# A change to a kernel

A Trainium2 kernel in raw Bass. Each change is traced through the code before it is run; then its result is given, and at the end why.

## The inputs

From the reference program:

~~~python
kernel_name = 'mk_seq_postln_d2_jaxref_r8_29ec37'
~~~

The reference program's inputs, by name, type and shape:

~~~text
L0_attn_resid_pre: float32 [8, 256, 128]
L0_attn_W_Q: float32 [16, 128, 64]
L0_attn_b_Q: float32 [16, 64]
L0_attn_W_K: float32 [16, 128, 64]
L0_attn_b_K: float32 [16, 64]
L0_attn_W_V: float32 [16, 128, 64]
L0_attn_b_V: float32 [16, 64]
L0_attn_W_O: float32 [16, 64, 128]
L0_attn_b_O: float32 [128]
L0_attn_ln1_w: float32 [128]
L0_attn_ln1_b: float32 [128]
L0_attn_ln2_w: float32 [128]
L0_attn_ln2_b: float32 [128]
L0_ffn_Wr: float32 [128, 16]
L0_ffn_br: float32 [16]
L0_ffn_W1: float32 [16, 128, 256]
L0_ffn_b1: float32 [16, 256]
L0_ffn_W2: float32 [16, 256, 128]
L0_ffn_b2: float32 [16, 128]
L1_attn_W1: float32 [1, 128]
L1_attn_b1: float32 [128]
L1_attn_W2: float32 [256, 128]
L1_ffn_wqkv: float32 [2, 128, 1536]
L1_ffn_q_scale: float32 [2, 64]
L1_ffn_k_scale: float32 [2, 64]
L1_ffn_wo: float32 [2, 512, 128]
L1_ffn_ln_g: float32 [2, 128]
L1_ffn_ln_b: float32 [2, 128]
L1_ffn_w1: float32 [2, 128, 682]
L1_ffn_b1: float32 [2, 682]
L1_ffn_w2: float32 [2, 341, 128]
L1_ffn_b2: float32 [2, 128]
~~~

## The kernel

This version passes the check below. Parts that the changes do not touch are left out, as marked.

~~~python
import concourse.bass as bass
from concourse import mybir
from contextlib import ExitStack
F32 = mybir.dt.float32
BF16 = mybir.dt.bfloat16
I32 = mybir.dt.int32
ALU = mybir.AluOpType
ACT = mybir.ActivationFunctionType
AX = mybir.AxisListType
P = 128
D = 128
B, S = 8, 256
TB = S // P
NT = B * TB
CH = 4
NC = NT // CH
EPS = 1e-5
H0, DH = 16, 64
# ... lines 19 to 21 left out
NE, HE = 16, 256
# ... lines 23 to 27 left out
TURN_BANKS, UP_BANKS, DOWN_BANKS = (0, 1, 6), (2, 3), (4, 5, 7)
WROW = HE + KE
LAYERS, H1, WIN = 2, 8, 64
INNER = H1 * DH
PAIRS1 = H1 // 2
# ... lines 33 to 42 left out
def build_program(nc, A, out):
    with ExitStack() as ctx:
        def sb(name, shape, dt=F32):
            return ctx.enter_context(nc.sbuf_tensor(name, shape, dt))
        def sem(name):
            return ctx.enter_context(nc.semaphore(name))
# ... lines 49 to 51 left out
        ident = sb("ident", [P, P])
# ... lines 53 to 83 left out
        qks = sb("qks", [P, 2, LAYERS, DH])
        rot = sb("rot", [P, LAYERS, 4, TB, DH])
        stream = sb("stream", [P, 3 * NT, D])
# ... lines 87 to 90 left out
        big = sb("big", [P, SLOTS * S])
# ... lines 92 to 99 left out
        def carve(which, dims, dt=F32):
# ... lines 101 to 109 left out
        def from_scratch(*dims):
            return carve(1, dims)
        xT = sb("xT", [P, NT * P])
# ... lines 113 to 116 left out
        rstd = sb("rstd", [P, 4, CH])
        x_in = [sem(f"x_in{c}") for c in range(NC)]
        w_in = sem("w_in")
        rows_zero = sem("rows_zero")
        rows_in = [sem(f"rows_in{i}") for i in range(2)]
        qkv_in, wo_in, bias_in = sem("qkv_in"), sem("wo_in"), sem("bias_in")
        const_ready = sem("const_ready")
        vec_ps = sem("vec_ps")
        vec_ready = sem("vec_ready")
        VEC_TURNED = 1
        bo_ps = sem("bo_ps")
        phase_done = sem("phase_done")
        xt_done = sem("xt_done")
        START_BANKS = (4, 5, 7, 4)
        def apart(eng):
            eng.wait_ge(const_ready, 1)
# ... lines 133 to 139 left out
        rows_var, rows_rstd, a_xn, a_tr = (sem(n) for n in ("rows_var", "rows_rstd", "a_xn", "a_tr"))
        xn = x3
        bv_wide = acc[:, 0:PAIRS0, :]
        bv_ready = sem("bv_ready")
        bo_ready = sem("bo_ready")
# ... lines 145 to 156 left out
        outside_dve, outside_pe = sem("outside_dve"), sem("outside_pe")
        XSUM, VDIAG, VOUT, TURNED = 1, 2, 3, 4
        VTOT, VPROJ, TURN = 1, 2, 3
        nb = [from_scratch(4) for i in range(2)]
# ... lines 161 to 163 left out
        d_fill = sem("d_fill")
        xd = nc.dram_tensor("routed_in", (NE * EROWS, D), F32, kind="Internal").ap()
        xd_fill = xd.rearrange("(g p r) d -> p g (r d)", g=SLOTS, p=P)
        staged = [sem(f"b_staged{i}") for i in range(4)]
        (b_zero, b_qk, b_qksb, b_v, b_vsb, b_s, b_nb, b_e, b_r, b_p, b_t0, b_t1, b_pt0, b_pt1, b_z, b_zsb) = (
            sem(f"b_{n}") for n in ("zero", "qk", "qksb", "v", "vsb", "s", "nb", "e", "r", "p", "t0", "t1",
# ... lines 170 to 174 left out
        def later(count):
            return not isinstance(count, int) or count > 0
# ... lines 177 to 200 left out
        (c_x0, c_o, c_mid, c_u, c_var, c_rstd, c_x1, c_xtps, c_xt, c_lg, c_sub, c_exp,
         c_acc) = (sem(f"c_{n}") for n in (
# ... lines 203 to 239 left out
        x_tile = [sem(f"x_tile{i}") for i in range(XB)]
        o_tile = [sem(f"o_tile{i}") for i in range(3)]
# ... lines 242 to 250 left out
        (d_w1s, d_tiles, d_w, d_b1, d_route, d_rank, d_sent, d_tr, d_xT, d_up, d_g, d_down, d_out) = (
            sem(f"d_{n}") for n in ("w1s", "tiles", "w", "b1", "route", "rank", "sent", "tr", "xT", "up", "g", "down", "out"))
        got_in = [sem(f"got{b}") for b in range(6)]
        at[0] = 0
        def two(make, *dims):
            return [make(*dims) for _ in range(2)]
        rn = two(from_big, TB)
        nrm = two(from_big, TB, D)
        xnT = [from_big(2 * S) for _ in range(4)]
        rel = two(from_big, TB * S)
        zb = two(from_big, S)
        az = two(from_big, S)
        sp = two(from_big, S)
        x2_at = at[0]
        x2 = [from_big(TB, D) for _ in range(B)]
        OUT0_BANK = 1
        (e_var, e_rstd, e_nrm, e_xnps, e_xn, e_sim, e_rel, e_ctr, e_log, e_sp,
         e_o, e_y, e_yvar, e_yrstd) = (sem(f"e_{n}") for n in (
             "var", "rstd", "nrm", "xnps", "xn", "sim", "rel", "ctr", "log",
             "sp", "o", "y", "yvar", "yrstd"))
        def batch_live(b):
            return 0 <= b < B
        def run_batches(batch, last):
            for b in range(-2, last + 1):
                batch(b)
        at[0], at[1] = 0, 0
        qkT1 = two(from_big, 2, PAIRS1, S)
        at[0] = x2_at
        v1_odd = from_big(TB, INNER)
        vmid = two(from_big, INNER)
        sq1 = two(from_big, INNER)
        t1 = two(from_big, INNER)
        t2 = two(from_big, INNER)
        assert at[0] <= GOT_AT
        at[0] = GOT_AT
        qk_first = from_big(2 * INNER)
# ... lines 287 to 302 stand in the diff
        h2T = from_scratch(S)
# ... lines 304 to 317 stand in the diff
            return not isinstance(m, int) or 0 <= m < UNITS
        QK_BANK = (4, 6, 3, 5)
        V_BANK = (4, 5)
        TURN_QK = ((4, 2), (6, 7))
        SCORES = ((0, 1), (2, 3), (0, 1), (2, 3))
        TURN_P = ((7, 6), (1, 0))
        Z_BANK = (7, 5)
        OUT_BANK, SHIFT_BANK, NORMED_BANK, FFN_BANK = 5, 2, 4, 6
        HIDDEN = ((1, 0), (3, 7))
        RANK = (1, 0, 3, 2)
        def x_bank(m):
            return bank((3, 4)[m] if m < 2 else 1)
        def scores_both(a):
            lo, hi = SCORES[a]
            return psum[:, lo:hi + 1, 0:S]
# ... lines 333 to 336 left out
        def rotated(m, i):
            return f_rot, m * 4 + i + 1, m
        def projected_v(m, t):
            return f_v[t], m + 1, m
        def turned(m, half_):
            return f_trs, m * 4 + 2 * half_ + 2, m
        def scored(m, a):
            return f_e, m * 4 + RANK[a] + 1, m
        def turned_p(m, half_, r):
            return (f_pt0, f_pt1)[r], m * 2 + half_ + 1, m
        def summed(m, half_):
            return f_zsb, m * 2 + half_ + 1, m
# ... lines 349 to 354 left out
        ENDS_AFTER = {UNITS - 1: (0,), UNITS: (1,), UNITS + 1: (2,), UNITS + 2: (3,), UNITS + 3: (4,)}
        def turned_probs(half_, r):
            return bank(TURN_P[half_][r]).rearrange("p (b n) -> p b n", n=DH)
        def turned_probs_half(half_, r):
            return pt1[half_].rearrange("p a h t n -> p (a h t) n")[:, :, r * DH:(r + 1) * DH]
        spare = w_qkv0[:, :, :].rearrange("p a n -> p (a n)")
        wqkv1s = (wqkv1[:, :], spare[:, 0:3 * INNER])
# ... lines 362 to 387 left out
        out_sem = sem("out_sem")
# ... lines 389 to 391 left out
        def _(sp_):
# ... lines 393 to 401 left out
            for j, name in enumerate("QKV"):
                for h in range(2):
                    o = j * P + h * DH
                    sp_.dma_start(w_qkv0[:, :, o:o + DH],
                                  A[f"L0_attn_W_{name}"].rearrange("(a two) d k -> two d a k", two=2)[h]).then_inc(qkv_in, 16)
# ... lines 407 to 413 left out
            def stage(b, a, g, s):
# ... lines 415 to 418 left out
                sp_.dma_start(xst[s][:], xT[:, bass.ds(b * S, S)]).then_inc(staged[s], 16)
                fill(g)
            def fill(g):
                sp_.dma_start(xd_fill[:, bass.ds(g, 1), :].rearrange("p a n -> p (a n)"), zfill[:]).then_inc(d_fill, 16)
# ... lines 423 to 425 left out
            def rows(r, n, src, w=P):
                sp_.dma_start(vrows[1][r:r + n, 0:w], src).then_inc(rows_in[1], 16)
# ... lines 428 to 435 left out
            def load(dst, src):
                sp_.dma_start(dst, src).then_inc(w_in, 16)
# ... lines 438 to 446 left out
            for j, name in enumerate(("q", "k")):
                load(qks[:, j], A[f"L1_ffn_{name}_scale"].rearrange("a b -> (a b)").partition_broadcast(P)
                     .rearrange("p (a b) -> p a b", a=LAYERS))
            layer1_load(load, 0, ("qk", "v", "o", "f1", "f2"))
            for g in range(4):
                fill(g)
            with sp_.Fori(1, B) as b:
                with sp_.Fori(0, PAIRS0 // 4) as pp:
                    for r in range(4):
                        stage(b, pp * 4 + r, b * PAIRS0 + pp * 4 + r, r)
# ... lines 457 to 465 left out
            layer1_load(second, 1, ("qk", "v", "o", "f1", "f2"))
            sp_.wait_ge(layer_in, 7 * 16)
            for ready in (f_wqk, f_wv, f_wwo, f_wf1, f_wf2):
                sp_.sem_inc(ready, UNITS)
# ... lines 470 to 472 left out
            def fetch(j):
# ... lines 474 to 476 left out
                sp_.dma_start(xtile[j % XB], xd[bass.ds(row, P), :]).then_inc(x_tile[j % XB], 16)
            def put(j, n):
                sp_.wait_ge(d_out, j + n)
                sp_.dma_start(od[j * P:(j + n) * P, :].rearrange("(t p) d -> p t d", p=P),
                              otile[:, j % 6:j % 6 + n, :]).then_inc(o_tile[j // 2 % 3], 16)
            for j in range(TILES + XB):
                if j < TILES:
                    fetch(j)
# ... lines 485 to 490 stand in the diff
                sp_.dma_start(outc[:, o:o + n, :], x5[:, o:o + n, :]).then_inc(out_sem, 16)
            sp_.wait_ge(out_sem, 16 * len(ENDS))
        @block.gpsimd
        def _(pool):
            def row_rstd(c):
                pool.wait_ge(rows_var, c + 1)
                pool.tensor_tensor(rstd[:, c, :], ve[:, c, :], mhalf[:, 0:CH], ALU.pow).then_inc(rows_rstd, 1)
            pool.memset(ident[:], 0.0)
# ... lines 499 to 502 left out
            pool.affine_select(out=ident[:], in_=ident[:], compare_op=ALU.not_equal, fill=1.0, base=0,
# ... lines 504 to 516 left out
            pool.affine_select(out=batch_rows[:], in_=batch_rows[:], compare_op=ALU.is_ge, fill=0.0, base=0,
                               pattern=[[-H0, B]], channel_multiplier=1)
# ... lines 519 to 522 left out
            pool.affine_select(out=band[:], in_=band[:], compare_op=ALU.is_ge, fill=NEG, base=WIN,
                               pattern=[[0, TB], [1, P]], channel_multiplier=-1)
            pool.affine_select(out=batch_rows[:], in_=batch_rows[:], compare_op=ALU.is_ge, fill=0.0, base=H0 - 1,
                               pattern=[[H0, B]], channel_multiplier=-1)
# ... lines 527 to 530 left out
            pool.memset(band[0:WIN, 1, WIN:P], 0.0)
            pool.affine_select(out=lower[:], in_=lower[:], compare_op=ALU.is_ge, fill=0.0, base=-1,
                               pattern=[[1, P]], channel_multiplier=-1)
            pool.tensor_copy(identb[:], ident[:])
# ... lines 535 to 551 left out
            def normalise(g, s, t):
# ... lines 553 to 555 left out
                pool.tensor_tensor(y, y, rs[s][:, t, :].unsqueeze(2).to_broadcast([P, 2, n]), ALU.mult).then_inc(b_p, 1)
# ... lines 557 to 576 left out
            def ln_rstd(c, which):
                k = 2 * (c % 2) + which
                pool.tensor_tensor(rstd[:, k, :], ve[:, k, :], mhalf[:, 0:CH], ALU.pow).then_inc(c_rstd, 1)
            def residual(c):
                pool.wait_ge(c_mid, c + 1)
                pool.tensor_tensor(uC[c % 2], mid[c % 2], x0[:, c * CH:(c + 1) * CH, :], ALU.add).then_inc(c_u, 1)
# ... lines 583 to 613 left out
            def first_weights(j):
# ... lines 615 to 617 left out
                pool.tensor_copy(w1s[j % 3], w1all[:, bass.ds(expert, 1), :].rearrange("p a n -> p (a n)")
# ... lines 619 to 627 left out
            def gather(b):
                for t in range(b * TB, (b + 1) * TB):
                    for k in range(2):
                        pool.indirect_dma_start(out=got[k][t], out_offset=None, in_=od,
                                                in_offset=bass.IndirectOffsetOnAxis(ap=backi[:, k, t:t + 1], axis=0)
                                                ).then_inc(got_in[b % 6], 16)
            def norm_rstd(b):
                pool.wait_ge(e_var, b + 1)
                pool.tensor_tensor(rstd[:, b % 2, :], ve[:, b % 2, :], mhalf[:, 0:2 * TB], ALU.pow).then_inc(e_rstd, 1)
            def end_rstd(b):
                pool.wait_ge(e_yvar, b + 1)
                pool.tensor_tensor(rstd[:, 2 + b % 2, 0:TB], ve[:, 2 + b % 2, 0:TB], mhalf[:, 0:TB],
                                   ALU.pow).then_inc(e_yrstd, 1)
            def batch(b):
                if batch_live(b): norm_rstd(b)
# ... lines 643 to 656 stand in the diff
                j, t = 1 - i // 2, i % 2
                if later(m * 2 - 2):
                    pool.wait_ge(f_tr, m * 2 - 2)
                pool.wait_ge(f_rot, m * 4 + i + 1)
                pool.tensor_tensor(qk[m % 2][t][:, j * INNER:(j + 1) * INNER], t1[i % 2], t2[i % 2],
                                   ALU.add).then_inc(f_add, 1)
            def inverse_norm(m, j):
# ... lines 664 to 681 stand in the diff
                pool.wait_ge(f_var, m + 1)
                pool.tensor_tensor(rstd[:, 0, 0:TB], ve[:, 0, 0:TB], mhalf[:, 0:TB], ALU.pow).then_inc(f_rstd, 1)
            def normalise1(m, a):
                if not live(m):
                    return
# ... lines 687 to 719 stand in the diff
                                   ALU.pow).then_inc(rows_rstd, 1)
            def last_rstds():
# ... lines 722 to 736 stand in the diff
        def _(act):
            act.wait_ge(vec_ps, 1)
            act.activation(vec[:, 0:R_B1], bank(6)[:, 0:R_B1], ACT.Copy)
            act.drain()
            act.activation(w_qkv0[:, :, 3 * P], vec[:, R_BQ:R_BQ + PAIRS0], ACT.Copy, scale=DH ** -0.5)
            act.activation(w_qkv0[:, :, 3 * P + 1], vec[:, R_BK:R_BK + PAIRS0], ACT.Copy)
            act.activation(bv_wide, vec[:, R_BV:R_BV + PAIRS0].unsqueeze(2).to_broadcast([P, PAIRS0, P]),
                           ACT.Copy).then_inc(bv_ready, 1)
            act.drain()
            for c in range(NC):
                act.wait_ge(a_tr, c + 1)
                act.activation(xT[:, c * CH * P:(c + 1) * CH * P], bank(START_BANKS[c]), ACT.Identity,
                               scale=vec[:, R_LN1W:R_LN1W + 1], bias=vec[:, R_LN1B:R_LN1B + 1]).then_inc(xt_done, 1)
            def qk_out(g, r):
# ... lines 751 to 753 left out
                if later(g - 1):
                    act.wait_ge(b_s, g - 1)
                act.activation(qT[s][:], bank(6)[:, 0:S], ACT.Identity, bias=w[:, 3 * P:3 * P + 1],
                               scale=DH ** -0.5)
                act.activation(kT[s][:], bank(6)[:, S:2 * S], ACT.Identity,
                               bias=w[:, 3 * P + 1:3 * P + 2]).then_inc(b_qksb, 1)
            def expo(g, s, t):
                act.wait_ge(b_nb, g + 1)
                if later(g - 1):
                    act.wait_ge(b_t1, g - 1)
                for h in range(2):
                    last = act.activation(pr[s][:, t, h, :], scores_of(s)[:, h, t * S:(t + 1) * S], ACT.Exp,
                                          bias=nb[s][:, 2 * t + h:2 * t + h + 1],
                                          accum_out=sm[s][:, 2 * t + h:2 * t + h + 1])
                last.then_inc(b_e, 1)
            def probs_out(g):
                act.wait_ge(b_t0, g + 1)
                if later(g):
# ... lines 772 to 784 left out
            def turned_out_x1(c):
                act.wait_ge(c_xtps, c + 1)
                act.activation(xT[:, c * CH * P:(c + 1) * CH * P], bank(4 + c % 2), ACT.Copy).then_inc(c_xt, 1)
            def doubled(c):
                act.wait_ge(c_x1, c + 1)
                act.activation(base[:, c * CH:(c + 1) * CH, :].rearrange("p t d -> p (t d)"),
                               acc[:, c * CH:(c + 1) * CH, :].rearrange("p t d -> p (t d)"), ACT.Copy,
                               scale=2.0).then_inc(c_acc, 1)
# ... lines 793 to 810 left out
            def gelu(j):
# ... lines 812 to 814 left out
                for kt in range(KE):
                    last = act.activation(gE[j % 3][:, kt, :], bank(UP_BANKS[j % 2])[:, kt * P:(kt + 1) * P], ACT.Gelu,
                                          bias=w1s[j % 3][:, HE + kt:HE + kt + 1])
                last.then_inc(d_g, 1)
# ... lines 819 to 833 left out
            def counter_out(b):
# ... lines 835 to 844 left out
                act.activation(a, a, ACT.Ln, bias=onecol[:]).then_inc(e_log, 1)
# ... lines 846 to 849 left out
            def shift_in(m):
# ... lines 851 to 853 left out
                act.wait_ge(f_xT, m + 1)
                if later(m - 2):
                    act.wait_ge(f_vps[0], m - 2)
                act.activation(hT[s][0:64, :], x_bank(m)[0:64, 0:S], ACT.Copy)
                act.activation(hT[s][64:P, 1:S], x_bank(m)[64:P, 0:S - 1], ACT.Copy).then_inc(f_hT, 1)
            def square(m, i):
                if not live(m):
                    return
                act.wait_ge(f_qk, m * 4 + i + 1)
                if later(m * 4 + i - 1):
                    act.wait_ge(f_rot, m * 4 + i - 1)
                act.activation(sq1[i % 2], bank(QK_BANK[i]), ACT.Square).then_inc(f_sq, 1)
            def value_out(m, t):
# ... lines 867 to 869 left out
                if later(m * 2 - 2):
                    act.wait_ge(f_z, m * 2 - 2)
                act.activation(v1[m % 2][:, t, :], bank(V_BANK[t]), ACT.Copy).then_inc(f_v[t], 1)
            def turned_out(m, half_):
                if not live(m):
                    return
                act.wait_ge(f_tr, m * 2 + half_ + 1)
                if later(m * 4 - 4):
                    act.wait_ge(f_s, m * 4 - 4)
                for u in range(2):
                    act.activation(qkT1[m % 2][:, :, 2 * half_:2 * half_ + 2, u * P:(u + 1) * P],
                                   bank(TURN_QK[half_][u]).rearrange("p (j b n) -> p j b n", j=2, b=2),
                                   ACT.Copy).then_inc(f_trs, 1)
            def expo(m, a):
                if not live(m):
                    return
                act.wait_ge(f_nb, m * 4 + RANK[a] + 1)
                if later(m * 2 + a // 2 - 1):
                    act.wait_ge(f_t, m * 2 + a // 2 - 1)
# ... lines 889 to 897 stand in the diff
                    return
                act.wait_ge(f_t, m * 2 + half_ + 1)
                if later(m):
                    act.wait_ge(f_z, m * 2 + half_ - 1)
                act.activation(turned_probs_half(half_, 0), turned_probs(half_, 0), ACT.Copy).then_inc(f_pt0, 1)
            def z_out(m, half_):
                if not live(m):
                    return
                act.wait_ge(f_z, m * 2 + half_ + 1)
                if later(m - 1):
                    act.wait_ge(f_wo, m - 1)
                act.activation(oT1[m % 2][:, 2 * half_:2 * half_ + 2, :].rearrange("p a n -> p (a n)"),
                               bank(Z_BANK[half_]), ACT.Copy).then_inc(f_zsb, 1)
            def normed_out(m):
# ... lines 912 to 915 left out
                if later(m):
                    act.wait_ge(f_a, m)
                act.activation(h2T[:], bank(NORMED_BANK)[:, 0:S], ACT.Identity,
                               scale=lvec(m)[:, 0:1], bias=lvec(m)[:, 1:2]).then_inc(f_h2, 1)
            def gelus(m):
# ... lines 921 to 923 left out
                if later(m):
                    act.wait_ge(f_hg, m)
                for c, (o, w) in enumerate(FCH):
                    last = act.activation(gl[0:w, c, :], hidden_bank(1, c), ACT.Gelu, bias=lvec(m)[0:w, 5 + c:6 + c])
                last.then_inc(f_gl, 1)
# ... lines 929 to 962 left out
        def _(pe):
            pe.wait_ge(const_ready, 1)
            pe.wait_ge(rows_in[0], 16 * N_ROWS[0])
            pe.transpose(bank(6)[:, 0:P], vrows[0][:], ident[:]).then_inc(vec_ps, 1)
# ... lines 967 to 1086 left out
            pe.transpose(bank(4)[:, 0:P], outside[:], ident[:]).then_inc(outside_pe, 1)
# ... lines 1088 to 1099 left out
            pe.transpose(bank(0)[:, 0:P], vrows[1][:], ident[:]).then_inc(vec_ps, 1)
# ... lines 1101 to 1146 left out
            def turn_tile(j):
# ... lines 1148 to 1150 left out
                pe.transpose(bank(TURN_BANKS[j % 3])[:, 0:P], xtile[j % XB], ident[:]).then_inc(d_tr, 1)
# ... lines 1152 to 1179 left out
            def turn0(b):
# ... lines 1181 to 1183 left out
                for t in range(TB):
                    pe.transpose(bank(0)[:, t * P:(t + 1) * P], x2[b][:, t, :], ident[:])
                    mm = pe.transpose(bank(0)[:, S + t * P:S + (t + 1) * P], nrm[b % 2][:, t, :], ident[:])
# ... lines 1187 to 1210 left out
                    mm = pe.matmul(o, sp[b % 2][:, t * P:(t + 1) * P], w2c[:, 1, :], start=False, stop=True)
                mm.then_inc(e_o, 1)
            def batch(b):
                if batch_live(b - 1): counter(b - 1)
                if batch_live(b): similarities(b)
                if batch_live(b - 2): out0(b - 2)
                if batch_live(b + 1): turn0(b + 1)
# ... lines 1218 to 1231 stand in the diff
                    return
                if i == 0:
                    pe.wait_ge(f_wqk, m + 1)
                    pe.wait_ge(f_hT, m + 1)
                    freed(pe, (f_h2, m - 3, m - 4), turned(m - 2, 0), projected_v(m - 3, 0), rotated(m - 1, 0))
                elif i == 1:
                    freed(pe, (f_x, m - 4 + B, m - 5), turned(m - 2, 1), turned_p(m - 3, 0, 1), rotated(m - 1, 1))
                elif i == 2:
                    freed(pe, (f_gl, m - 3, m - 4), scored(m - 2, 3), scored(m - 2, 1), rotated(m - 1, 2))
                else:
                    freed(pe, projected_v(m - 1, 1), (f_xm, m - 2, m - 3), summed(m - 3, 1), rotated(m - 1, 3))
                j, t = 1 - i // 2, i % 2
                pe.matmul(bank(QK_BANK[i]), hT[m % 3][:, t * P:(t + 1) * P], wqkv1s[m // B][:, j * INNER:(j + 1) * INNER],
                          start=True, stop=True).then_inc(f_qk, 1)
            def project_v(m, t):
# ... lines 1247 to 1250 left out
                else:
                    pe.wait_ge(f_wv, m + 1)
                    freed(pe, (f_xm, m - 1, m - 2), summed(m - 2, 1), rotated(m, 3))
                pe.matmul(bank(V_BANK[t]), hT[m % 3][:, t * P:(t + 1) * P], wqkv1s[m // B][:, 2 * INNER:3 * INNER],
                          start=True, stop=True).then_inc(f_vps[t], 1)
            def turn_qk(m, half_):
                if not live(m):
                    return
                if half_ == 0:
# ... lines 1260 to 1266 stand in the diff
                    freed(pe, turned_p(m - 1, 0, 1), rotated(m + 1, 1), rotated(m, 1))
                    freed(pe, turned_p(m - 1, 0, 0), (f_gl, m - 2, m - 3), summed(m - 2, 0), turned(m - 1, 1))
                for j in range(2):
                    for b_ in range(2):
                        for t in range(TB):
                            for r in range(2):
                                rows = slice(r * DH, (r + 1) * DH)
                                o = (j * PAIRS1 + 2 * half_ + b_) * P
                                c = (j * 2 + b_) * P + t * DH
                                mm = pe.transpose(bank(TURN_QK[half_][r])[:, c:c + DH], qk[m % 2][t][rows, o:o + P],
                                                  ident[rows, rows])
                mm.then_inc(f_tr, 1)
            def scores1(m, a):
                if not live(m):
                    return
                pe.wait_ge(f_trs, m * 4 + 2 * (a // 2) + 2)
# ... lines 1283 to 1285 left out
                elif a == 0:
                    freed(pe, turned_p(m - 1, 1, 1), (f_hg, m - 2, m - 3), scored(m - 1, 2))
                    freed(pe, (f_hT, m + 3, m + 2), turned_p(m - 1, 1, 0), (f_hg, m - 2, m - 3), scored(m - 1, 2),
                          (f_hT, m + 2, m + 1), (f_hT, m + 1, m))
# ... lines 1290 to 1292 left out
                for u in range(2):
                    for h in range(2):
                        rows = slice(h * DH, (h + 1) * DH)
                        pe.matmul(bank(SCORES[a][h])[u * WIN:(u + 1) * WIN, 0:S], identb[rows, rows],
                                  (band if u == h else band_swapped)[rows].rearrange("p t n -> p (t n)"),
                                  start=True, stop=False, skip_group_check=True)
                for t in range(TB):
                    for u in range(2):
                        for h in range(2):
# ... lines 1302 to 1304 left out
                            elif t == 1:
                                keys, n = k[:, WIN:3 * WIN], P
                            else:
                                keys, n = k[:, 0:WIN], WIN
                            o = u * P + t * WIN
                            mm = pe.matmul(bank(SCORES[a][h])[u * WIN:(u + 1) * WIN, t * P:t * P + n],
                                           qkT1[s][h * DH:(h + 1) * DH, 0, a, o:o + WIN], keys, start=False, stop=True,
                                           skip_group_check=True)
                mm.then_inc(f_s, 1)
            def turn_probs1(m, half_):
                if not live(m):
                    return
                pe.wait_ge(f_p, m * 2 + half_ + 1)
                pe.wait_ge(f_pp, m * 2 + half_ + 1)
                if half_ == 0:
                    freed(pe, (f_gl, m - 1, m - 2), summed(m - 1, 0), turned(m, 1))
                    freed(pe, rotated(m + 2, 1), (f_x, m - 2 + B, m - 3), turned(m, 1))
                else:
                    freed(pe, (f_hg, m - 1, m - 2), scored(m, 2))
                for a in range(2):
                    for h in range(2):
                        for t in range(TB):
                            for r in range(2):
                                rows = slice(r * DH, (r + 1) * DH)
                                mm = pe.transpose(turned_probs(half_, r)[:, (a * 2 + h) * TB + t, :],
                                                  p1[2 * half_ + a][rows, h, t, :], ident[rows, rows])
                mm.then_inc(f_t, 1)
            def values1(m, half_):
                if not live(m):
                    return
                s = m % 2
                pe.wait_ge(f_pt0, m * 2 + half_ + 1)
                pe.wait_ge(f_pt1, m * 2 + half_ + 1)
# ... lines 1338 to 1344 stand in the diff
                for a in range(2):
                    for v, t, o, n in ((v1[s][:, 0, :], 0, 0, P), (vmid[s], 1, 0, WIN), (v1[s][:, 1, :], 1, WIN, WIN)):
                        for h in range(2):
                            c = a * S + t * P + o
                            d = (2 * (2 * half_ + a) + h) * DH
                            mm = pe.matmul(bank(Z_BANK[half_])[h * DH:(h + 1) * DH, c:c + n], v[:, d:d + DH],
                                           pt1[half_][:, a, h, t, o:o + n], start=True, stop=True, skip_group_check=True)
                mm.then_inc(f_z, 1)
            def attn_out(m):
# ... lines 1354 to 1356 left out
                pe.wait_ge(f_zsb, m * 2 + 2)
                for t in range(TB):
                    for a in range(PAIRS1):
                        mm = pe.matmul(bank(OUT_BANK)[:, t * P:(t + 1) * P], oT1[m % 2][:, a, t * P:(t + 1) * P],
                                       wo1s[m // B][:, a, :], start=(a == 0), stop=(a == PAIRS1 - 1))
                mm.then_inc(f_wo, 1)
            def shift_mid(m):
                if not live(m):
                    return
                pe.wait_ge(f_xm, m + 1)
                freed(pe, scored(m + 1, 3), (f_hn, m, m - 1), scored(m, 3))
                o = shifted()
                pe.matmul(o, shift[:], xm[m % 2][:, :, DH:P], start=True, stop=False, skip_group_check=True)
                pe.matmul(o[:, 1, :], carry[:], xm[m % 2][:, 0, DH:P], start=False, stop=True,
                          skip_group_check=True).then_inc(f_sh, 1)
            def turn_normed(m):
                if not live(m):
                    return
                pe.wait_ge(f_hn, m + 1)
                freed(pe, turned(m + 2, 0), projected_v(m + 1, 0), projected_v(m, 0))
                for t in range(TB):
                    mm = pe.transpose(bank(NORMED_BANK)[:, t * P:(t + 1) * P], hn[:, t, :], ident[:])
# ... lines 1379 to 1450 left out
        def _(dve):
            def ln_stats(src, n, k, ready):
# ... lines 1453 to 1458 left out
                dve.tensor_scalar(ve[:, k, 0:n], mv[:, k, 0:n, 1], EPS, None, ALU.add).then_inc(ready, 1)
            def ln_apply(dst, src, n, k):
                for t in range(n):
                    last = dve.tensor_scalar(dst(t), src(t), mv[:, k, t, 0:1], rstd[:, k, t:t + 1],
# ... lines 1463 to 1480 left out
            dve.tensor_tensor(bo_all[:], bo_all[:], bank(5)[:, 0:D], ALU.add).then_inc(bo_ready, 1)
# ... lines 1482 to 1493 left out
            def z_out(g):
                dve.wait_ge(b_z, g + 1)
                apart(dve)
                dve.tensor_copy(zT[:, g, :], bank(7)[:, S:2 * S]).then_inc(b_zsb, 1)
            def inverse_sums(g, s, t):
                dve.wait_ge(b_e, g * 2 + t + 1)
                if later(g - 1):
                    dve.wait_ge(b_p, g * 2 - 2)
                dve.reciprocal(rs[s][:, t, :], sm[s][:, 2 * t:2 * t + 2]).then_inc(b_r, 1)
            def probs_out(g):
                dve.wait_ge(b_t1, g + 1)
                if later(g):
                    dve.wait_ge(b_z, g)
                dve.tensor_copy(turned_half(1), turned_bank(1)).then_inc(b_pt1, 1)
            def mask_scores(g, s):
                dve.wait_ge(b_s, g + 1)
                diagonal = scores_of(s).rearrange("p h (b n) -> p h b n", n=P)[:, :, 0:4:3, :]
                dve.tensor_tensor(diagonal, diagonal, mask, ALU.mult)
                dve.drain()
            def neg_max(g, s, t):
                if t == 0:
                    dve.tensor_reduce(nb[s][:, 0:2], scores_of(s)[:, :, 0:P + 1], AX.X, ALU.max, negate=True)
                else:
                    dve.tensor_reduce(nb[s][:, 2:4], scores_of(s)[:, :, S:2 * S], AX.X, ALU.max,
                                      negate=True).then_inc(b_nb, 1)
            def v_out(g, r):
                dve.wait_ge(b_v, g + 1)
                if later(g - 3):
                    dve.wait_ge(b_z, g - 3)
                dve.tensor_copy(vS[r][:], bank(7)[:, 0:S].rearrange("p (t n) -> p t n", t=TB)).then_inc(b_vsb, 1)
            def slot(g, r, q):
# ... lines 1525 to 1531 left out
                if slot_live(g + 2): inverse_sums(g + 2, s, 1)
                if isinstance(g, int) and g == -2:
                    dve.wait_ge(outside_pe, VPROJ)
                    dve.tensor_tensor(vout[:], bank(5)[:, 0:D].unsqueeze(1).to_broadcast([P, B, D]),
                                      batch_rows[:].unsqueeze(2).to_broadcast([P, B, D]), ALU.mult).then_inc(outside_dve, 1)
                if slot_live(g + 2): v_out(g + 2, (r + 2) % 4)
            run_slots(dve, slot)
            dve.wait_ge(outside_pe, TURN)
# ... lines 1540 to 1545 stand in the diff
                        dve.tensor_tensor(rot[:, la, 2 * j, t, :], tab[:, 2 * j, t, :], qks[:, j, la, :], ALU.mult)
                        for a, b_ in ((0, 32), (32, 0)):
                            dve.tensor_tensor(rot[:, la, 2 * j + 1, t, a:a + 32], tab[:, 2 * j + 1, t, a:a + 32],
                                              qks[:, j, la, b_:b_ + 32], ALU.mult)
            dve.wait_ge(c_x0, 1)
            def mid_stats(c):
                dve.wait_ge(c_o, c + 1)
                dve.tensor_tensor(mid[c % 2], bank(6 + c % 2).rearrange("p (t d) -> p t d", t=CH),
                                  x3[:, c * CH:(c + 1) * CH, :], ALU.add)
                dve.drain().then_inc(c_mid, 1)
                ln_stats(lambda t: mid[c % 2][:, t, :], CH, 2 * (c % 2), c_var)
                for t in range(CH):
                    dve.scalar_tensor_tensor(acc[:, c * CH + t, :], mid[c % 2][:, t, :], mv[:, 2 * (c % 2), t, 0:1], ln2w[:],
                                             ALU.subtract, ALU.mult)
                dve.drain()
            def post_stats(c):
# ... lines 1562 to 1564 left out
                for t in range(CH):
                    dve.scalar_tensor_tensor(y[:, t, :], y[:, t, :], rstd[:, 2 * (c % 2), t:t + 1], uC[c % 2][:, t, :],
                                             ALU.mult, ALU.add)
# ... lines 1568 to 1573 left out
            def select(c):
                dve.wait_ge(c_lg, c + 1)
                dve.tensor_tensor(chunk(lg, c), bank(2 + c % 2)[:, 0:CH * NE].rearrange("p (t e) -> p t e", t=CH),
                                  br[:].unsqueeze(1).to_broadcast([P, CH, NE]), ALU.add)
# ... lines 1578 to 1697 left out
            def out_tile(j):
# ... lines 1699 to 1701 left out
                dve.tensor_tensor(otile[:, j % 6, :], bank(DOWN_BANKS[j % 3])[:, 0:D], w2s[j % 6][:, KE * D:(KE + 1) * D],
                                  ALU.add).then_inc(d_out, 1)
# ... lines 1704 to 1726 left out
            def norm_stats(b):
# ... lines 1728 to 1735 left out
                dve.tensor_scalar(ve[:, k, 0:TB], mv[:, k, 0:TB, 1], EPS, None, ALU.add).then_inc(e_var, 1)
            def normed(b):
# ... lines 1738 to 1744 left out
                for t in range(TB):
                    last = dve.tensor_scalar(nrm[k][:, t, :], acc[:, b * TB + t, :], mv[:, k, t, 0:1], rn[k][:, t:t + 1],
                                             ALU.subtract, ALU.mult)
                last.then_inc(e_nrm, 1)
            def softplus(b):
# ... lines 1750 to 1752 left out
                dve.scalar_tensor_tensor(sp[b % 2][:], zb[b % 2][:], 0.0, az[b % 2][:], ALU.max, ALU.add).then_inc(e_sp, 1)
            def end_stats(b):
                y = x2[b]
                dve.wait_ge(e_o, b + 1)
                dve.tensor_tensor(y[:], y[:], bank(OUT0_BANK)[:, 0:S].rearrange("p (t d) -> p t d", t=TB), ALU.add)
                dve.drain().then_inc(e_y, 1)
                ln_stats(lambda t: y[:, t, :], TB, 2 + b % 2, e_yvar)
            def end_apply(b):
                dve.wait_ge(e_yrstd, b + 1)
                ln_apply(lambda t: x3[:, b * TB + t, :], lambda t: x2[b][:, t, :], TB, 2 + b % 2).then_inc(f_x, 1)
# ... lines 1763 to 1769 left out
            def fixed_parts():
                for s in range(3):
                    dve.memset(hT[s][64:P, 0:1], 0.0)
# ... lines 1773 to 1775 left out
            def rotate(m, i):
# ... lines 1777 to 1779 left out
                dve.wait_ge(f_sq, m * 4 + i + 1)
                o3 = lambda v: v.rearrange("p (h k) -> p h k", k=DH)
                dve.tensor_reduce(ssx[:, t, j * H1:(j + 1) * H1, 0], o3(sq1[i % 2]), AX.X, ALU.add)
                if later(m * 4 + i - 1):
                    dve.wait_ge(f_add, m * 4 + i - 1)
                src = o3(bank(QK_BANK[i]))
                o1, o2 = o3(t1[i % 2]), o3(t2[i % 2])
# ... lines 1787 to 1818 stand in the diff
                dve.wait_ge(f_e, m * 4 + RANK[a] + 1)
                if a % 2:
                    dve.reciprocal(rs1[a][:], sm1[a][:]).then_inc(f_r, 1)
                    return
                dve.reciprocal(rs1[a][:], sm1[a][:])
                dve.drain()
                dve.tensor_tensor(p1[a], p1[a], rs1[a].unsqueeze(3).to_broadcast([P, 2, TB, P]), ALU.mult).then_inc(f_p, 1)
            def probs_out(m, half_):
                if not live(m):
                    return
                dve.wait_ge(f_t, m * 2 + half_ + 1)
                if later(m):
                    dve.wait_ge(f_z, m * 2 + half_ - 1)
                dve.tensor_copy(turned_probs_half(half_, 1), turned_probs(half_, 1)).then_inc(f_pt1, 1)
            def residual_mid(m):
                if not live(m):
                    return
                dve.wait_ge(f_wo, m + 1)
                dve.tensor_tensor(xm[m % 2][:], stream[:, bass.ds(m * TB, TB), :],
                                  bank(OUT_BANK)[:, 0:S].rearrange("p (t d) -> p t d", t=TB), ALU.add).then_inc(f_xm, 1)
            def residual_out(m):
# ... lines 1840 to 1842 left out
                dve.tensor_tensor(stream[:, bass.ds(m * TB + NT, TB), :], xm[m % 2][:],
                                  bank(FFN_BANK)[:, 0:S].rearrange("p (t d) -> p t d", t=TB), ALU.add).then_inc(f_x, 1)
            def mid_parts(m, t):
                return xm[m % 2][:, t, 0:DH], shifted()[:, t, :]
            def stats_mid(m):
                if not live(m):
                    return
                dve.wait_ge(f_sh, m + 1)
# ... lines 1851 to 1857 left out
                dve.tensor_scalar(ve[:, 0, 0:TB], mv[:, 0, 0:TB, 1], EPS, None, ALU.add).then_inc(f_var, 1)
            def normed_mid(m):
                if not live(m):
                    return
                dve.wait_ge(f_rstd, m + 1)
                if later(m):
                    dve.wait_ge(f_h2ps, m)
                for t in range(TB):
                    for k, part in enumerate(mid_parts(m, t)):
                        last = dve.tensor_scalar(hn[:, t, k * DH:(k + 1) * DH], part, mv[:, 0, t, 0:1], rstd[:, 0, t:t + 1],
                                                 ALU.subtract, ALU.mult)
                last.then_inc(f_hn, 1)
            def gate(m):
# ... lines 1871 to 1874 left out
                if later(m):
                    dve.wait_ge(f_w2, m)
                for c, (o, w) in enumerate(FCH):
                    last = dve.scalar_tensor_tensor(hg[0:w, c, :], hidden_bank(0, c), lvec(m)[0:w, 2 + c:3 + c],
                                                    gl[0:w, c, :], ALU.add, ALU.mult)
                last.then_inc(f_hg, 1)
            def finish(e):
# ... lines 1882 to 1884 left out
                dve.tensor_tensor(y, y, x3[:, o:o + n, :], ALU.add)
# ... lines 1886 to 1892 left out
            def step(n):
                normalise1(n - 2, 0)
                normalise1(n - 2, 3)
                residual_mid(n - 3)
                rotate(n, 1)
                stats_mid(n - 3)
                normalise1(n - 2, 2)
                gate(n - 4)
                normed_mid(n - 3)
                probs_out(n - 2, 0)
# ... lines 1903 to 1909 stand in the diff
                if n == UNITS + 3:
                    finish_apply(3)
                residual_out(n - 4)
                norm_floor(n, 0)
                normalise1(n - 1, 1)
                neg_max(n - 1, 3)
                rotate(n + 1, 0)
                neg_max(n - 1, 2)
                if n > UNITS - 1 and n < UNITS + 3:
                    finish_apply(n - UNITS)
                for e in ENDS_AFTER.get(n, ()):
                    finish(e)
                if n == UNITS + 3:
# ... lines 1923 to 1949 left out
def rotary_tables():
    import numpy as np
    half = np.arange(0, DH, 2, dtype=np.float32)
# ... lines 1953 to 1957 left out
    scale = (base[None, :] ** power[:, None]).astype(np.float32)
# ... lines 1959 to 1977 left out
~~~

## The check

Each version is built for the chip and then run in the instruction-level simulator with its race detector on. The run must end, and the outputs must be finite and agree with the reference within bounds. A version can fail by a data race, a semaphore race, a deadlock, NaN or inf, wrong values, a read of memory that it has not written, or a refusal by the build. The simulator fills memory that was never written with NaN and refuses most reads of bytes that still belong to an earlier tile.

## Change 1, to the kernel above

~~~diff
--- before.py
+++ after.py
@@ -287,16 +287,13 @@
         qk_odd = two(from_big, 2 * INNER)
         v1 = [from_big(TB, INNER), v1_odd]
         qk = [[qk_first, from_big(2 * INNER)], qk_odd]
-        xc = from_scratch(TB, D)
         hT = [from_scratch(S) for _ in range(3)]
         p1 = [from_scratch(2, TB, P) for _ in range(PAIRS1)]
         pt1 = [from_scratch(2, 2, TB, P) for _ in range(2)]
         ssx = from_scratch(TB, 2 * H1, 2)
         ss = from_scratch(TB, 2 * H1)
         rqk = from_scratch(TB, 2 * H1)
-        rq8 = two(from_scratch, TB, H1)
-        nrq8 = two(from_scratch, TB, H1)
-        mx1, nb1, sm1, rs1 = ([from_scratch(2, TB) for _ in range(PAIRS1)] for _ in range(4))
+        nb1, sm1, rs1 = ([from_scratch(2, TB) for _ in range(PAIRS1)] for _ in range(3))
         oT1 = two(from_scratch, PAIRS1, S)
         xm = two(from_scratch, TB, D)
         hn = from_scratch(TB, D)
@@ -304,14 +301,15 @@
         gl = from_scratch(3, S)
         hg = from_scratch(3, S)
         UNITS = LAYERS * B
-        (f_xc, f_xT, f_hT, f_qk, f_sq, f_rot, f_add, f_ss, f_rk, f_kn, f_rq, f_rq8, f_tr, f_trs,
-         f_s, f_nb, f_e, f_p, f_r, f_pp, f_vm, f_t, f_pt0, f_pt1, f_z, f_zsb, f_wo, f_xm, f_sh, f_var, f_rstd, f_hn,
+        (f_xT, f_hT, f_qk, f_sq, f_rot, f_add, f_ss, f_kn, f_qn, f_tr, f_trs,
+         f_s, f_nb, f_e, f_p, f_r, f_pp, f_t, f_pt0, f_pt1, f_z, f_zsb, f_wo, f_xm, f_sh, f_var, f_rstd, f_hn,
          f_h2ps, f_h2, f_g, f_a, f_gl, f_hg, f_w2, f_x, f_wqk, f_wv, f_wwo, f_wf1, f_wf2) = (
              sem(f"f_{n}") for n in (
-                 "xc", "xT", "hT", "qk", "sq", "rot", "add", "ss", "rk", "kn", "rq", "rq8", "tr",
-                 "trs", "s", "nb", "e", "p", "r", "pp", "vm", "t", "pt0", "pt1", "z", "zsb", "wo", "xm", "sh", "var", "rstd",
+                 "xT", "hT", "qk", "sq", "rot", "add", "ss", "kn", "qn", "tr",
+                 "trs", "s", "nb", "e", "p", "r", "pp", "t", "pt0", "pt1", "z", "zsb", "wo", "xm", "sh", "var", "rstd",
                  "hn", "h2ps", "h2", "g", "a", "gl", "hg", "w2", "x", "wqk", "wv", "wwo", "wf1", "wf2"))
         f_vps, f_v = ([sem(f"f_{n}{t}") for t in range(TB)] for n in ("vps", "v"))
+        f_vm = [sem(f"f_vm{s}") for s in range(2)]
         layer_in = sem("layer_in")
         h_out = sem("h_out")
         def live(m):
@@ -485,6 +483,16 @@
                 if j >= XB and (j - XB) % 2:
                     put(j - XB - 1, 2)
             put(TILES - 1, 1)
+            def window_values(m):
+                s = m % 2
+                sp_.wait_ge(f_v[1], m + 1)
+                if later(m * 2 - 2):
+                    sp_.wait_ge(f_z, m * 2 - 2)
+                sp_.dma_start(vmid[s][0:WIN, :], v1[s][0:WIN, 1, :]).then_inc(f_vm[s], 16)
+                sp_.wait_ge(f_v[0], m + 1)
+                sp_.dma_start(vmid[s][WIN:P, :], v1[s][WIN:P, 0, :]).then_inc(f_vm[s], 16)
+            for m in range(UNITS):
+                window_values(m)
             outc = out.rearrange("b (t p) d -> p (b t) d", p=P)
             for e, (o, n) in enumerate(ENDS):
                 sp_.wait_ge(h_out, e + 1)
@@ -643,14 +651,6 @@
                 if batch_live(b + 2): gather(b + 2)
                 if batch_live(b - 4): end_rstd(b - 4)
             half = mhalf[:].rearrange("p (t h) -> p t h", t=TB)
-            def copy_x(m):
-                if not live(m):
-                    return
-                pool.wait_ge(f_x, m + 1)
-                if later(m):
-                    pool.wait_ge(f_xT, m)
-                apart(pool)
-                pool.tensor_copy(xc[:], stream[:, bass.ds(m * TB, TB), :]).then_inc(f_xc, 1)
             def add_rot(m, i):
                 if not live(m):
                     return
@@ -664,18 +664,17 @@
                 if not live(m):
                     return
                 pool.wait_ge(f_ss, m * 2 + 2 - j)
-                if j == 0 and later(m):
-                    pool.wait_ge(f_rq8, m)
                 o = rqk[:, :, j * H1:(j + 1) * H1]
-                pool.tensor_tensor(o, ss[:, :, j * H1:(j + 1) * H1], half, ALU.pow).then_inc((f_rq, f_rk)[j], 1)
-            def scale_keys(m):
-                if not live(m):
-                    return
+                pool.tensor_tensor(o, ss[:, :, j * H1:(j + 1) * H1], half, ALU.pow)
                 pool.drain()
+            def scale(m, j):
+                if not live(m):
+                    return
                 for t in range(TB):
-                    kk = qk[m % 2][t][:, INNER:].rearrange("p (h k) -> p h k", h=H1)
-                    last = pool.tensor_tensor(kk, kk, rqk[:, t, H1:].unsqueeze(2).to_broadcast([P, H1, DH]), ALU.mult)
-                last.then_inc(f_kn, 1)
+                    y = qk[m % 2][t][:, j * INNER:(j + 1) * INNER].rearrange("p (h k) -> p h k", h=H1)
+                    last = pool.tensor_tensor(y, y, rqk[:, t, j * H1:(j + 1) * H1].unsqueeze(2).to_broadcast([P, H1, DH]),
+                                              ALU.mult)
+                last.then_inc((f_qn, f_kn)[j], 1)
             def ln_rstd(m):
                 if not live(m):
                     return
@@ -687,33 +686,20 @@
                 pool.wait_ge(f_r, m * 2 + a // 2 + 1)
                 pool.tensor_tensor(p1[a], p1[a], rs1[a].unsqueeze(3).to_broadcast([P, 2, TB, P]),
                                    ALU.mult).then_inc(f_pp, 1)
-            def window_values(m):
-                if not live(m):
-                    return
-                s = m % 2
-                for t in range(TB):
-                    pool.wait_ge(f_v[t], m + 1)
-                if later(m * 2 - 2):
-                    pool.wait_ge(f_z, m * 2 - 2)
-                pool.tensor_copy(vmid[s][0:WIN, :], v1[s][0:WIN, 1, :])
-                pool.drain()
-                pool.tensor_copy(vmid[s][WIN:P, :], v1[s][WIN:P, 0, :])
-                pool.drain().then_inc(f_vm, 1)
             def step(n):
                 add_rot(n - 1, 2)
                 inverse_norm(n - 1, 1)
                 normalise1(n - 2, 1)
                 add_rot(n - 1, 3)
-                scale_keys(n - 1)
+                inverse_norm(n - 1, 0)
                 normalise1(n - 2, 3)
+                scale(n - 1, 1)
+                scale(n - 1, 0)
                 ln_rstd(n - 3)
                 for e in ENDS_AFTER.get(n - 1, ()):
                     end_rstd1(e)
                 add_rot(n, 0)
-                inverse_norm(n - 1, 0)
                 add_rot(n, 1)
-                window_values(n - 2)
-                copy_x(n + 2)
             def end_rstd1(e):
                 pool.wait_ge(rows_var, NC + e + 1)
                 pool.tensor_tensor(rstd[:, 2 + e % 2, :], ve[:, 2 + e % 2, :], mhalf[:, 0:CH],
@@ -722,15 +708,13 @@
                 end_rstd(6)
                 end_rstd(7)
             run_batches(batch, 5)
-            copy_x(0)
+            apart(pool)
             batch(6)
             add_rot(0, 0)
             batch(7)
             add_rot(0, 1)
-            copy_x(1)
             batch(8)
             batch(9)
-            copy_x(2)
             run_steps(step, last_rstds)
             end_rstd1(4)
         @block.scalar
@@ -889,9 +873,7 @@
                 for t in range(TB):
                     for h in range(2):
                         last = act.activation(p1[a][:, h, t, :], bank(SCORES[a][h])[:, t * P:(t + 1) * P], ACT.Exp,
-                                              bias=nb1[a][:, h, t:t + 1],
-                                              scale=rq8[m % 2][:, t, 2 * a + h:2 * a + h + 1],
-                                              accum_out=sm1[a][:, h, t:t + 1])
+                                              bias=nb1[a][:, h, t:t + 1], accum_out=sm1[a][:, h, t:t + 1])
                 last.then_inc(f_e, 1)
             def probs_out(m, half_):
                 if not live(m):
@@ -1218,14 +1200,14 @@
             def turn_x(m):
                 if not live(m):
                     return
-                pe.wait_ge(f_xc, m + 1)
+                pe.wait_ge(f_x, m + 1)
                 if m == 1:
                     pe.wait_ge(f_rot, 1)
                 else:
                     freed(pe, turned_p(m - 3, 1, 0), (f_hg, m - 4, m - 5), scored(m - 3, 2), scored(m - 3, 0),
                           (f_hT, m, m - 1))
                 for t in range(TB):
-                    mm = pe.transpose(x_bank(m)[:, t * P:(t + 1) * P], xc[:, t, :], ident[:])
+                    mm = pe.transpose(x_bank(m)[:, t * P:(t + 1) * P], stream[:, m * TB + t, :], ident[:])
                 mm.then_inc(f_xT, 1)
             def project1(m, i):
                 if not live(m):
@@ -1260,7 +1242,7 @@
                     if m == 0:
                         pe.wait_ge(e_y, B)
                     pe.wait_ge(f_kn, m + 1)
-                    pe.wait_ge(f_add, m * 4 + 4)
+                    pe.wait_ge(f_qn, m + 1)
                     freed(pe, projected_v(m - 1, 0), rotated(m + 1, 0), rotated(m, 0))
                     freed(pe, (f_hn, m - 1, m - 2), scored(m - 1, 3), scored(m - 1, 1), turned(m - 1, 0))
                 else:
@@ -1338,7 +1320,7 @@
                 if half_ == 0:
                     pe.wait_ge(f_v[0], m + 1)
                     pe.wait_ge(f_v[1], m + 1)
-                    pe.wait_ge(f_vm, m + 1)
+                    pe.wait_ge(f_vm[s], 32 * (m // 2 + 1))
                     freed(pe, turned(m + 1, 1), turned_p(m, 0, 0))
                 else:
                     freed(pe, rotated(m + 2, 3), projected_v(m + 1, 1), (f_xm, m, m - 1), projected_v(m, 1))
@@ -1540,6 +1522,8 @@
             dve.tensor_copy(outsideT[:], bank(4)[:, 0:P]).then_inc(outside_dve, 1)
             end_phase(dve, 2)
             dve.wait_ge(w_in, 16 * N_W)
+            dve.tensor_scalar(qks[:, 0], qks[:, 0], 8.0, None, ALU.mult)
+            dve.drain()
             for la in range(LAYERS):
                 for j in range(2):
                     for t in range(TB):
@@ -1787,32 +1771,24 @@
                 ca = rot[:, m // B, 2 * j, t, :].unsqueeze(1).to_broadcast([P, H1, DH])
                 cb = rot[:, m // B, 2 * j + 1, t, :].unsqueeze(1).to_broadcast([P, H1, DH])
                 dve.tensor_tensor(o1, src, ca, ALU.mult)
-                dve.tensor_tensor(o2[:, :, 0:32], src[:, :, 32:64], cb[:, :, 0:32], ALU.mult)
-                dve.tensor_tensor(o2[:, :, 32:64], src[:, :, 0:32], cb[:, :, 32:64], ALU.mult).then_inc(f_rot, 1)
+                halves = lambda v: v.rearrange("p h (s k) -> p h s k", s=2)
+                dve.tensor_tensor(halves(o2), halves(src)[:, :, ::-1, :], halves(cb), ALU.mult).then_inc(f_rot, 1)
             def norm_floor(m, j):
                 if not live(m):
                     return
                 dve.drain()
                 if later(m):
-                    dve.wait_ge((f_rq, f_rk)[j], m)
+                    dve.wait_ge((f_qn, f_kn)[j], m)
                 dve.tensor_reduce(ss[:, :, j * H1:(j + 1) * H1], ssx[:, :, j * H1:(j + 1) * H1, :], AX.X, ALU.max
                                   ).then_inc(f_ss, 1)
-            def query_scales(m):
-                if not live(m):
-                    return
-                dve.wait_ge(f_rq, m + 1)
-                if later(m - 1):
-                    dve.wait_ge(f_e, m * 4 - 4)
-                dve.tensor_scalar(rq8[m % 2][:], rqk[:, :, 0:H1], 8.0, None, ALU.mult)
-                dve.tensor_scalar(nrq8[m % 2][:], rqk[:, :, 0:H1], -8.0, None, ALU.mult).then_inc(f_rq8, 1)
             def neg_max(m, a):
                 if not live(m):
                     return
                 dve.wait_ge(f_s, m * 4 + RANK[a] + 1)
-                dve.tensor_reduce(mx1[a][:], scores_both(a).rearrange("p h (t n) -> p h t n", t=TB), AX.X, ALU.max)
-                dve.drain()
-                dve.tensor_tensor(nb1[a][:], mx1[a][:], nrq8[m % 2][:, :, 2 * a:2 * a + 2].rearrange("p t h -> p h t"),
-                                  ALU.mult).then_inc(f_nb, 1)
+                if later(m):
+                    dve.wait_ge(f_e, m * 4 + RANK[a] - 3)
+                dve.tensor_reduce(nb1[a][:], scores_both(a).rearrange("p h (t n) -> p h t n", t=TB), AX.X, ALU.max,
+                                  negate=True).then_inc(f_nb, 1)
             def normalise1(m, a):
                 if not live(m):
                     return
@@ -1903,7 +1879,6 @@
                 rotate(n, 2)
                 norm_floor(n, 1)
                 probs_out(n - 2, 1)
-                query_scales(n - 1)
                 neg_max(n - 1, 1)
                 neg_max(n - 1, 0)
                 rotate(n, 3)
~~~

### Trace

1. Hunks in order.
- Buffers: `xc`, `rq8`, `nrq8` and `mx1` go, so the scratch carving after them shifts.
- Semaphores: `f_xc`, `f_rk`, `f_rq`, `f_rq8` and the single `f_vm` go. `f_qn` and `f_vm[0..1]` arrive.
- SP: `window_values` becomes two DMAs per unit, placed before the output DMAs.
- Pool: `copy_x` and the Pool `window_values` go. `inverse_norm` drains, and `scale(m, j)` handles keys and queries.
- ACT: `expo` loses `scale=`.
- PE: `turn_x` reads `stream` after `f_x`. `turn_qk` waits `f_qn`. `values1` waits `f_vm[s]`.
- DVE: `qks[:, 0]` is multiplied by 8. `rotate` uses one reversed-halves product. `norm_floor` waits `f_qn`/`f_kn`. `query_scales` goes. `neg_max` is one negated reduce.

2. Arithmetic of the softmax. Before: exp(8·rq·s + nb), with nb = -8·rq·max. Now q is multiplied by `rqk[:, t, 0:H1]`, and 8 enters through `qks[:, 0]`. Is index 0 the query? The load enumerates `("q", "k")`, and `rot[:, la, 2 * j]` uses `qks[:, j, la]`. In `project1`, i = 2, 3 gives j = 0, and `add_rot` stores it at columns 0:INNER, the half that `scale(m, 0)` takes. The sum of squares comes from `sq1`, squared from the PSUM bank before rotation, so 8 does not cancel. The band term is now not multiplied by 8·rq; NEG is in a left-out line, and a mask large against raw scores should also swamp these bounded ones. Values agree.

3. The `qks` update. It follows `dve.wait_ge(w_in, 16 * N_W)`, and `dve.drain()` stands before the `rot` products. The drain closes the same-engine read after write, and no other printed line reads `qks`.

4. `rotate`. `halves(o2)` is [P, 8, 2, 32]. The source has free steps 64, -32, 1 starting at element 32; `halves(cb)` has 0, 32, 1. For s = 0: o2[0:32] = src[32:64]·cb[0:32]. For s = 1: src[0:32]·cb[32:64]. Both match the removed lines. Three free dims fit tensor_tensor, and only `src` is in PSUM. Is a negative step legal? The Trainium skill's SBUF page reports VectorE reads with a backward step giving the right bytes. Whether the builder's slicing takes `::-1` is not shown, so a small risk stays here.

5. Pool hazards for m = 0 at step n = 1. `add_rot(0,2)`, `inverse_norm(0,1)` with pow and drain, `add_rot(0,3)`, `inverse_norm(0,0)` with pow and drain, then `scale(0,1)` and `scale(0,0)`. All four `add_rot` of unit 0 precede the second drain, as do both pows. So `scale` reads settled `qk` and `rqk`. PE then waits `f_kn >= 1` and `f_qn >= 1`; the latter implies the fourth add, so dropping `f_add` loses nothing. `add_rot(2, ...)` waits `f_tr >= 2`, after both turns of unit 0.

6. `ss` reuse. `norm_floor(m, 0)` waits `f_qn >= m`, emitted by `scale(m-1, 0)`, after the pow that reads `ss` and its drain. Keys use `f_kn` alike. `f_ss`: order keys then queries gives 2m+1 and 2m+2, matching `m * 2 + 2 - j`.

7. Can Pool and DVE now lock? DVE step n reaches `norm_floor(n, 1)` wanting `f_kn >= n`. Pool step n must first pass `normalise1(n-2, 1)` (DVE step n-1), `add_rot(n-1, 3)` (`rotate(n-1, 3)`, step n-1), `inverse_norm(n-1, 0)` (`norm_floor(n-1, 0)`, step n-1) and `normalise1(n-2, 3)` (second line of DVE step n). All lie earlier on DVE. `rotate(n, 2)` wants `f_add >= 4n+1`, from Pool `add_rot(n, 0)`, behind `ln_rstd(n-3)`; DVE issued `stats_mid(n-3)` already. In the last steps, absent units skip through `live`. PE and ACT step orders are left out; `turn_qk(n-1)` now transitively needs `expo(n-2, 3)`, whose scores and `neg_max(n-2, 3)` belong to DVE step n-1. No printed line closes a cycle.

8. `neg_max`. It writes `nb1[a]`, previously read by `expo(m-1, a)`. That expo's count is 4(m-1)+RANK+1 = 4m+RANK-3, exactly the new wait. For m = 1, a = 1: RANK 0, wait 1, right. The output [P,2,TB] has the (h, t) order that `expo` indexes.

9. Window DMAs. m = 0: SP waits `f_v[1] >= 1`, copies partitions 0:64, waits `f_v[0] >= 1`, copies 64:128. Each adds 16 to `f_vm[0]`, and PE waits 32. m = 2: `f_z >= 2` means both halves of `values1(0)` are done, so no later increment can fill the earlier 32; PE waits 64. m = 15: `f_z >= 28`, PE waits 32·8 = 256 on `f_vm[1]`. The skill's DMA page warns of in-flight DMAs sharing a semaphore; both are awaited by the full sum, so the warning is met. `value_out(m+2)` waits `f_z >= 2m+2`, behind PE's `f_vm` wait, so the source is not overwritten early.

10. What did `vmid` hold before? `v1_odd` takes 1024 elements from `x2_at`, so `vmid[0]` lies on `x2[4]` and `x2[5]`, and `vmid[1]` on `x2[6]` and `x2[7]`. Could SP write before `end_apply` reads? The first DMA waits `f_v[1]`, fed by `project_v(0, 1)`, which is freed by `rotated(0, 3)`, a rotation in the later DVE steps. The `f_v[1]` wait coming first gives that order to both DMAs.

11. SP placement. Output DMAs now follow all the window copies. The copies need only compute engines, and no printed compute line waits on `out_sem`. The copies sit after `put(TILES - 1, 1)`, already required before the gathers. No cycle.

12. `turn_x` from `stream`. For m = 0..7, `f_x >= m+1` comes from `end_apply(m)`; for m = 8 the wait is 9, from `residual_out(0)`, writing `stream` rows at 16. m is an int because `wqkv1s[m // B]` indexes a tuple. The fp32 source and fp32 identity fit. Rows reach 31 of 48, and no printed line overwrites them afterwards.

13. Did `f_xc` carry other order? For m = 0 it implied `e_var >= 6` through Pool `batch(5)`; now `turn_x(0)` itself waits only `f_x >= 1`. The PE position of `turn_x(0)` is left out. Old `f_xc` did not cover units 6 and 7 either. For m = 1 `f_rot >= 1` still guards bank 4. For m = 2, bank 1: Pool's old chain reached only `e_yvar >= 6`, not unit 7. This stays possible, not shown.

14. Scratch shift. `hT[0]` moves to offset 0, `hT[1]` and `hT[2]` to locations formerly held by neighbours. All are phase-local; overlap with earlier scratch users depends on left-out phase waits. Total space shrinks.

15. Weighing: no printed line shows a fault. Riskiest access is the SP write into `vmid`, closed by the `f_v[1]` wait with `rotated(0, 3)` behind it and by `f_z >= 2m-2`. Residual risk lies in the lost order before `turn_x(0)` and in the reversed slice. The forecast is a pass.

Verdict before the run: it passes the check (chance of passing: 73 in 100).

### Result

The version failed with a data race.

~~~text
RaceCondition: Single-core race (core 0)
WRITE(big) without proper synchronization with prior op READ(big) which is DVE instruction #1140, but this WRITE is only synchronized with DVE instructions through #1134. The current op is SDMA packets on HWDGE queue of SP (qSPDynamicHW) engines 0,1,2,3,4,5,6,7,8,9,10,11,12,13,14,15 (#317 on engine 0).
Prior Instruction I-15424 : DVE TensorScalarPtr wait:S[e_yrstd]>=5 out=[dt.float32@stream_set+1024:[[6144, 128], [1, 128]]] in=[dt.float32@big_set+6148:[[16384, 128], [1, 128]], dt.float32@mv_set+16:[[32, 128], [1, 1]], dt.float32@rstd_set+8:[[16, 128], [1, 1]]] op0=AluOpType.subtract reverse0=False op1=AluOpType.mult reverse1=False apply_transpose=False is_tensor_scalar_addr=False is_scalar_tensor_tensor=False is_tensor_tensor_scan=False negate_second_output=False 
Current Instruction I-670 :  SP DMACopy wait:S[f_v1]>=1 out=[dt.float32@big_set+6148:[[16384, 64], [1, 512]]] in=[dt.float32@big_set+13856:[[16384, 64], [1, 512]]] queue=qSPDynamicHW mode=Copy oob_is_err=True cce_op=AluOpType.bypass single_packet=False ant_dge_precooked=False  update:S[f_vm0]+=16
~~~

## Trying a fix

The SP copy waits `S[f_v1]>=1` and writes `vmid[0]` at big+6148. The prior read there is DVE #1140, waiting `S[e_yrstd]>=5`: `end_apply(4)`, reading `x2[4]`. `v1_odd` takes 1024 elements from `x2_at`, so `vmid[0]` lies on `x2[4]` and `x2[5]`, and `vmid[1]` on `x2[6]` and `x2[7]`. `f_v[1]` leads back to a rotation of unit 0, but orders DVE only through #1134. Pool's removed `window_values` stood behind `normalise1(n - 2, 3)` and `add_rot(n, 1)`; moving it to SP dropped that order. A repair must order `vmid[0]` after `end_apply(5)` and `vmid[1]` after `end_apply(7)`: `f_x` at 6 and 8. Waiting on SP orders these writes; the same-slip write of `vmid[1]` is covered too.

~~~diff
--- before.py
+++ after.py
@@ -487,4 +487,6 @@
                 s = m % 2
                 sp_.wait_ge(f_v[1], m + 1)
+                if m < 2:
+                    sp_.wait_ge(f_x, B - 2 + 2 * m)
                 if later(m * 2 - 2):
                     sp_.wait_ge(f_z, m * 2 - 2)
~~~

Each `end_apply` adds one to `f_x`, so 6 and 8 cover the last readers of the bytes below `vmid[0]` and `vmid[1]`. Later increments come from DVE after the counted ones. Pool's old writes stood behind `rotate(2, 1)` and `rotate(3, 1)`, likely after these applies, so no cycle is expected. No space changes. The remaining risk is a race hidden so far, chiefly `turn_x(2)` on bank 1 without `f_xc`, and the output copies behind the window copies. Chance of passing: 77 in 100.

The patched version passed the check.

The run confirms that the race is gone and that no other fault shows in the simulator; the patched version was not run on a chip. The patch cures the fault with counts that fit each buffer, 6 for `vmid[0]` and 8 for `vmid[1]`. It gives up only the freedom of the first copies to start before those applies. That the waits close no cycle was judged partly from left-out DVE lines; the run shows no deadlock.

## Why change 1 failed

The message rests on this rule: a write on another queue needs waits, direct or through other queues, that order it after every earlier reader of its bytes, and a wait on the producer of the copied data covers those readers only if that producer follows them.

Before the change, `add_rot(n, 1)` of step 2 needed `f_rot >= 10` ahead of Pool's copy; DVE's in-order queue had likely passed `end_apply(4)` and `end_apply(5)` by then.

On a chip the engines order nothing without a semaphore, so the DMA may overwrite `x2[4]` before DVE reads it: real harm, not run.

The trace in hindsight. Step 10 found the overlap and asked the right question, then closed it on "a rotation in the later DVE steps". That assumed, with no line quoted, that every `end_apply` precedes `rotate(0, 3)` on DVE.

The printed Pool order argues against this. `add_rot(0, 0)` and `add_rot(0, 1)` stand before `batch(8)`, whose `end_rstd(b - 4)` is the one `end_apply(4)` awaits. `rotate(0, 3)` needs only `f_add >= 2` from Pool's adds, so it may run before `end_apply(4)`. Moreover `end_rstd(6)` and `end_rstd(7)` sit apart in `last_rstds`, passed to `run_steps`, so the last readers of `x2` likely overlap the new steps. No wait in the SP `window_values` of the change names `f_x`.

Step 15 repeated that closure, naming this very write as riskiest. The worry of step 13, order lost before `turn_x(0)`, applies equally to the patched version, which changes nothing there; the simulator pass shows no fault, and a chip was not run.

To carry over. When a copy moves to another queue, list the earlier readers and writers of every buffer its destination aliases, and find for the last of them on each compute engine, and for every DMA among them, a wait, direct or through other queues, that orders the copy after it; a wait on the source's producer proves it only if that producer is shown to follow them.
